# A change to a kernel

A Trainium2 kernel in raw Bass. Each change is traced through the code before it is run; then its result is given, and at the end why.

## The inputs

From the reference program:

~~~python
kernel_name = 'mk_metaformer_d4_conv_nhwc128_r4_5825f9'
~~~

The reference program's inputs, by name, type and shape:

~~~text
x: float32 [32, 16, 16, 32]
L0_conv_w_qkv: float32 [32, 384]
L0_conv_w_out: float32 [128, 32]
L0_conv_b_out: float32 [32]
L0_conv_ln_scale: float32 [32]
L0_ffn_sigma: float32 [16]
L0_ffn_phi: float32 [1024, 16]
L0_ffn_M_u: float32 [4, 3, 32, 32]
L0_ffn_M_phi_plus: float32 [4, 16, 32, 32]
L0_ffn_M_phi_minus: float32 [4, 16, 32, 32]
L0_ffn_log_weights: float32 [4]
L0_ffn_gumbel: float32 [4]
L1_conv_Wa1: float32 [32, 16]
L1_conv_ba1: float32 [16]
L1_conv_Wa2: float32 [32, 16]
L1_conv_ba2: float32 [16]
L1_conv_Wb1: float32 [32, 16]
L1_conv_bb1: float32 [16]
L1_conv_Wb2: float32 [32, 16]
L1_conv_bb2: float32 [16]
L1_conv_ln2_g: float32 [16]
L1_conv_ln2_b: float32 [16]
L1_conv_Wg: float32 [32, 32]
L1_conv_bg: float32 [32]
L1_conv_Wz: float32 [16, 32]
L1_conv_bz: float32 [32]
L1_ffn_W: float32 [32, 32]
L1_ffn_V: float32 [32, 32]
L1_ffn_gamma: float32 [32]
L1_ffn_beta: float32 [32]
L2_conv_W: float32 [9, 32, 32]
L2_ffn_gate_w: float32 [16, 32]
L2_ffn_gate_b: float32 [16]
L2_ffn_weight1: float32 [16, 33, 128]
L2_ffn_weight2: float32 [16, 129, 32]
L3_conv_W: float32 [9, 32, 32]
L3_ffn_W: float32 [32, 32]
L3_ffn_V: float32 [32, 32]
L3_ffn_gamma: float32 [32]
L3_ffn_beta: float32 [32]
~~~

## The kernel

This version passes the check below. Parts that the changes do not touch are left out, as marked.

~~~python
from contextlib import ExitStack
import concourse.bass as bass
from concourse import mybir
F32 = mybir.dt.float32
I32 = mybir.dt.int32
ALU = mybir.AluOpType
ACT = mybir.ActivationFunctionType
AX = mybir.AxisListType.X
P = 128
B, H, W, C = 32, 16, 16, 32
T = H * W
NQ = P // C
G = B // NQ
NT = T // NQ
CH = 4
BANK = G * T // CH
QH = NT // CH
TC = T // CH
HEADS, DH = 4, 32
KF = 16
FRACS = 4
AR = 3
CT = 16
E, HID, TOPK = 16, 128, 8
TAPS = 9
LN_CONV, LN_TOK = 1e-6, 1e-5
BUSY = {2: 2, 3: 2, 4: 1, 5: 1, 7: 0}
BUSY_ROW, BUSY_START, BUSY_BACK = 1, 3, 1
BUSY_EXPERTS = (4, 1, 2, 1, 4)
WX_EARLY = [0, 2]
FILT_FROM = 5
ACT_BD = 3
RES = 8
PASS = T // RES
HALF = G // 2
STEPS = 18
STRIP_Q, NQ_STRIPS, R_NORMS = 2, 2, [2, 5, 7]
BUSY_BN = (3, 1, 2)
SETTLED = 2.0 ** -20
CONSTS = [("centre", P), ("mean32", P), ("ident", P), ("quarter", P), ("ones", 1), ("par16", 8)]
W_ATTN = [("wv_t", P), ("wo_bd", P), ("wk", NQ * P), ("wq", NQ * P), ("bout", 1), ("lnsc", 1)]
W_STU = [("phi_cols", T), ("sigma", 1), ("lw", FRACS), ("gum", FRACS)]
W_LATE = [("wa", P), ("wb", P), ("wg", P), ("ab_bias", 4 * CT), ("bg", 1), ("wz", 8 * C), ("wz_rows", P), ("g2", 1),
          ("b2", 1), ("bz", 1),
          ("rwt0", P), ("rvt0", P), ("rgam0", 1), ("rbet0", 1), ("band0", 3 * P),
          ("rwt1", P), ("rvt1", P), ("rgam1", 1), ("rbet1", 1), ("band1", 3 * P),
          ("gwc", NQ * E), ("gb", 1), ("w2b", E)]
def width(parts):
    return sum(n for _, n in parts)
def build(nc, force_steps=False, **d):
    x, out = d["x"], d["out"]
    with ExitStack() as ctx:
        def sb(name, shape, dt=F32):
            return ctx.enter_context(nc.sbuf_tensor(name, shape, dt))
        def sem(name):
            return ctx.enter_context(nc.semaphore(name))
        xQ = sb("xQ", [P, G, T])
        xR = sb("xR", [P, NT, B])
        xN = xR[:, :, :].rearrange("p (g k) c -> p g k c", g=G)
        xn = sb("xn", [P, G * T])
        xnQ = xn[:, :].rearrange("p (g t) -> p g t", g=G)
        xnH = xR[:, :, :].rearrange("p t b -> p (t b)").rearrange("p (h g w) -> p h g w", h=H, g=G)
        sq = sb("sq", [P, 2, BANK])
        lnv = sb("lnv", [P, 2, BANK])
        rs = sb("rs", [P, 2, BANK])
        attn_scratch = sb("attn_scratch", [P, 9216])
        N_FILT, N_RAW, N_TOEP = (AR + T) * C, FRACS * C * C, (T + T // 2 + T // 4 + T // 8) * C
        arena = sb("arena", [P, N_FILT + N_RAW + N_TOEP])
        bank = ctx.enter_context(nc.psum_tensor("bank", [P, 8, BANK], F32))
        def pack(name, parts):
            tile = sb("sb_" + name, [P, width(parts)])
            at, cols = 0, {}
            for part, n in parts:
                cols[part] = tile[:, at:at + n]
                at += n
            return tile, cols
        consts, c_ = pack("consts", CONSTS)
        centre = c_["centre"]
        mean32 = c_["mean32"]
        ident, ones, quarter = c_["ident"], c_["ones"], c_["quarter"]
        par16 = c_["par16"]
        w_attn, c_ = pack("w_attn", W_ATTN)
        wq = c_["wq"].rearrange("p (q n) -> p q n", q=NQ)
        wk = c_["wk"].rearrange("p (q n) -> p q n", q=NQ)
        wv_t, wo_bd, bout, lnsc = c_["wv_t"], c_["wo_bd"], c_["bout"], c_["lnsc"]
        wvo = sb("wvo", [P, NQ, P])
# ... lines 87 to 94 left out
        SEG_T = [T, T // 2, T // 4, T // 8]
        SEG_AT = [0, T, T + T // 2, T + T // 2 + T // 4]
        toep = arena[:, N_FILT + N_RAW:].rearrange("p (t e) -> p t e", e=C)
        N_DIFF = (2 * QH - 1) * 4 * C
        diff12, diff32 = (arena[:, n * N_DIFF:(n + 1) * N_DIFF].rearrange("p (t e) -> p t e", e=C) for n in range(2))
        x01 = arena[:, 2 * N_DIFF:2 * N_DIFF + QH * B]
        both = arena[:, 2 * N_DIFF + QH * B:2 * N_DIFF + 2 * QH * B]
# ... lines 102 to 116 left out
        def S(name):
            if name not in s:
                s[name] = sem(name)
            return s[name]
        def chunkQ(a, j):
            return a[:, 2 * j:2 * j + 2, :]
        def tokens(a, j):
            return a[:, :, TC * j:TC * j + TC]
        def by_batch(a):
            return a.rearrange("p (g t) -> p g t", g=G)
        def flat(a, j):
            return a[:, j * BANK:(j + 1) * BANK]
        xQf = xQ[:, :, :].rearrange("p g t -> p (g t)")
        xRf = xR[:, :, :].rearrange("p t b -> p (t b)")
        LN_TRI, LN_RNN = 3, 4
        def grid_cols(a, k):
            return a.rearrange("p (n j) -> p n j", j=W)[:, :, 4 * k:4 * k + 4]
        LN_EPS = [LN_CONV, LN_TOK, LN_TOK, LN_CONV, LN_TOK, LN_CONV, LN_TOK, LN_CONV, LN_TOK]
        def var_bank(i):
            return (4 if i // CH == LN_TRI else 6) + i % 2
        def ln_centre(pe, i, src):
            pe.matmul(bank[:, i % CH, :], centre, src, start=True, stop=True).then_inc(S("ln_centred"), 1)
        def ln_spread(pe, i):
            pe.wait_ge(S("ln_squared"), i + 1)
            if i >= 2:
                pe.wait_ge(S("ln_logged"), i - 1)
            pe.matmul(bank[:, var_bank(i), :], mean32, sq[:, i % 2, :], start=True, stop=True)\
                .then_inc(S("ln_var"), 1)
        def ln_pe(pe, k, src, ready, centre_of=ln_centre):
            ready(0)
            centre_of(pe, CH * k, src(0))
            for j in range(CH):
                if j + 1 < CH:
                    ready(j + 1)
                    centre_of(pe, CH * k + j + 1, src(j + 1))
                ln_spread(pe, CH * k + j)
        def ln_centre_r(pe, i, src):
            q = i % CH
            for r in range(NQ):
                last = pe.matmul(bank[C * r:C * r + C, q, :], centre[:, C * q:C * q + C], src[:, :, r:T:NQ],
                                 start=True, stop=True)
            last.then_inc(S("ln_centred"), 1)
        def ln_pe_r(pe, k, src, ready):
            def ready_at(q):
                if q == 0:
                    ready()
                if q >= STRIP_Q:
                    pe.wait_ge(S("strips"), NQ_STRIPS * R_NORMS.index(k) + q - STRIP_Q + 1)
            def centre_of(pe, i, s):
                if i % CH >= STRIP_Q:
                    ln_centre(pe, i, strips[:, i % CH - STRIP_Q, :])
                else:
                    ln_centre_r(pe, i, s)
            ln_pe(pe, k, lambda q: src, ready_at, centre_of)
        strips = attn_scratch[:, 0:NQ_STRIPS * BANK].rearrange("p (k n) -> p k n", n=BANK)
        def copy_strips(dve, src):
            for q in range(STRIP_Q, NQ):
                for r in range(NQ):
                    last = dve.tensor_copy(by_batch(strips[C * r:C * r + C, q - STRIP_Q, :]),
                                           src[C * q:C * q + C, :, r:T:NQ])
                last.then_inc(S("strips"), 1)
        def ln_apply_r(dve, q, i):
            dve.tensor_tensor(xn[:, :].rearrange("p (n g q) -> p q g n", g=G, q=NQ)[:, q], by_batch(bank[:, q, :]),
                              by_batch(rs[:, i % 2, :]), ALU.mult).then_inc(S("ln_applied"), 1)
        def ln_square(act, i):
            act.wait_ge(S("ln_centred"), i + 1)
            if i >= 2:
                act.wait_ge(S("ln_var"), i - 1)
            act.activation(sq[:, i % 2, :], bank[:, i % CH, :], ACT.Square).then_inc(S("ln_squared"), 1)
        def ln_rstd(act, i):
            act.wait_ge(S("ln_var"), i + 1)
            if i >= 2:
                act.wait_ge(S("ln_rstd"), i - 1)
            act.activation(lnv[:, i % 2, :], bank[:, var_bank(i), :], ACT.Ln, bias=LN_EPS[i // CH])\
                .then_inc(S("ln_logged"), 1)
            act.wait_ge(S("ln_logged"), i + 1)
            if i >= 2:
                act.wait_ge(S("ln_applied"), i - 1)
            act.activation(rs[:, i % 2, :], lnv[:, i % 2, :], ACT.Exp, scale=-0.5).then_inc(S("ln_rstd"), 1)
        def ln_act(act, k):
            ln_square(act, CH * k)
            for j in range(CH):
                if j + 1 < CH:
                    ln_square(act, CH * k + j + 1)
                ln_rstd(act, CH * k + j)
        def ln_dve(dve, k, apply=None):
            for j in range(CH):
                i = CH * k + j
                dve.wait_ge(S("ln_rstd"), i + 1)
                if apply is None:
                    dve.tensor_tensor(flat(xn, j), bank[:, j, :], rs[:, i % 2, :], ALU.mult)\
                        .then_inc(S("ln_applied"), 1)
                else:
                    apply(j, i)
        at = [0, attn_scratch]
        def cut(n):
            at[0] += n
            assert at[0] <= (9216 if at[1] is attn_scratch else 24000)
            return at[1][:, at[0] - n:at[0]]
        def buf(n, k=2):
            return cut(n * k).rearrange("p (k n) -> p k n", k=k)
# ... lines 218 to 233 left out
        U = CH * NQ
        XM_END = 12288
# ... lines 236 to 239 left out
        assert at[0] == XM_END
        xmQ = by_batch(xm)
        a_in = cut(1024)
        b_in = cut(1024)
# ... lines 244 to 261 left out
        at[0] = XM_END
        carry = cut(H * 6 * B).rearrange("p (h w b) -> p h w b", h=H, w=6)
        at[0] = 0
        lg = cut(1024).rearrange("p (j t) -> p j t", j=4)
# ... lines 266 to 278 left out
        def filter_turn(i, part):
            n = 2 * (i - FILT_FROM) + part
            return [n] if 0 <= n < C // 2 else []
        def back(j, q, r):
            return xQ[C * q:C * q + C, :, TC * j + r:TC * j + TC:NQ]
        def before(h, r):
            return y_[:, h, RES - 1, 0:PASS, :] if r == 0 else y_[:, h, r - 1, 1:PASS + 1, :]
        xsQ = by_batch(xRf)
        def state_sum(i, r):
            at_r = [a[:, :, r:T:RES].rearrange("p (h g) n -> p h g n", h=2) for a in ([xsQ, xnQ][i], xQ)]
            return at_r[0], at_r[1], y_[:, :, r, 1:PASS + 1, :].rearrange("p h n g -> p h g n")
        def store(engine, qs):
            for half in range(2):
                engine.wait_ge(S("out_rows"), half + 1)
                gs = slice(G // 2 * half, G // 2 * half + G // 2)
                for q in qs:
                    engine.dma_start(out.rearrange("(g q) h w c -> q (h w) g c", q=NQ)[q]
                                     .rearrange("(r k) g c -> r g k c", k=8)[:, gs],
                                     xN[C * q:C * q + C, gs, :, :]).then_inc(S("stored"), 16)
# ... lines 298 to 303 left out
            def load(name, dst, src):
                sp.dma_start(dst, src).then_inc(S(name), 16)
# ... lines 306 to 325 left out
        def _(pool):
            n = [0]
            def link(ins):
                n[0] += 1
                ins.then_inc(S("pool_step"), 1)
                pool.wait_ge(S("pool_step"), n[0])
# ... lines 332 to 335 left out
            def q_normalise(u):
                pool.wait_ge(S("q_weight"), u + 1)
                if u >= 3:
                    pool.wait_ge(S("attn_ps"), u - 2)
                link(pool.tensor_tensor(qn[:, u % 3, :], qe[:, u % 2, :], qw[:, u % 2, :], ALU.mult))
                pool.sem_inc(S("q_norm"), 1)
# ... lines 342 to 358 left out
            def add_states(i):
                pool.wait_ge(S("x_early"), RES * (i + 1))
                pool.wait_ge(S("verdict"), i + 1)
                by_steps = pool.value_load(unsettled[0:1, i:i + 1], min_val=0, max_val=1)
                with pool.If(by_steps != 0):
                    pool.wait_ge(S("y_final"), i + 1)
                    for r in range(RES):
                        pool.tensor_tensor(*state_sum(i, r), ALU.add).then_inc(S(f"x_again{i}"), 1)
                        pool.wait_ge(S(f"x_again{i}"), r + 1)
                pool.sem_inc(S(f"x_rnn{i}"), 1)
            pool.wait_ge(S("x_tri"), CH)
            link(pool.memset(carry[:, :, 0, :], 0.0))
            link(pool.memset(carry[:, :, 5, :], 0.0))
            pool.sem_inc(S("edges"), 1)
            add_states(0)
            add_states(1)
        @block.tensor
        def _(pe):
            mm = pe.matmul
            def full(ps, lhsT, rhs):
                return mm(ps, lhsT, rhs, start=True, stop=True)
            def keep_busy(n, k, cols=BANK):
                for _ in range(n):
                    full(bank[:, k, 0:cols], ident, consts[:, 0:cols])
            pe.wait_ge(S("wvo_zero"), 1)
            for _ in range(BUSY_START):
                full(bank[:, 4, :], wvo[:, 0, :], wvo[:, :, :])
            pe.wait_ge(S("consts_in"), 16)
            ln_pe(pe, 0, ln_src[0], lambda j: pe.wait_ge(S("xq_in"), j + 1))
            def filters(m):
                if m == 0:
                    pe.wait_ge(S("phi_cols"), 1)
                    pe.wait_ge(S("wm_seg"), 1)
                else:
                    pe.wait_ge(S("filt_sb"), m)
                for e in (2 * m, 2 * m + 1):
                    last = full(bank[:, 1, (e % 2) * T:(e % 2 + 1) * T],
                                wm_raw.rearrange("p f (d e) -> p (f d) e", e=C)[:, :, e], phi_cols)
                last.then_inc(S("filt_ps"), 1)
            pe.wait_ge(S("w_attn_in"), 16)
            pe.wait_ge(S("ln_logged"), CH)
            full(bank[:, 6, 0:P], wv_t, wo_bd).then_inc(S("wvo_ps"), 1)
            def attn_proj(u):
                j, q = divmod(u, NQ)
                pe.wait_ge(S("ln_applied"), j + 1)
                if u == 0:
                    pe.wait_ge(S("ln_applied"), CH)
                    pe.wait_ge(S("wvo"), 1)
                if u >= 2:
                    pe.wait_ge(S("k_exp"), u - 1)
                full(bank[:, 5 * (u % 2), :], wk[:, q, :], flat(xn, j)).then_inc(S("k_ps"), 1)
                if u >= 1:
                    pe.wait_ge(S("q_shift"), u)
                full(bank[:, 2, :], wq[:, q, :], flat(xn, j)).then_inc(S("q_ps"), 1)
                if u >= 1:
                    pe.wait_ge(S("v_sb"), u)
                for i in range(4):
                    last = full(bank[:, 4, i * P:(i + 1) * P], xn[:, j * BANK + i * P:j * BANK + (i + 1) * P],
                                wvo[:, q, :])
                last.then_inc(S("v_ps"), 1)
            def attn_mid(u):
                pe.wait_ge(S("k_exp"), u + 1)
                if u >= 1:
                    pe.wait_ge(S("k_rows"), u)
                for i in range(4):
                    last = pe.transpose(bank[:, 3, i * P:(i + 1) * P], kE[:, u % 2, i * P:(i + 1) * P], ident)
                last.then_inc(S("k_tr"), 1)
            def attn_ctx(u):
                pe.wait_ge(S("k_rows"), u + 1)
                pe.wait_ge(S("v_sb"), u + 1)
                if u >= 1:
                    pe.wait_ge(S("ctx_sb"), u)
                for g in range(2):
                    for h in range(2):
                        i = 2 * g + h
                        last = mm(bank[:, 6, g * P:(g + 1) * P], kN[:, u % 2, i * P:(i + 1) * P],
                                  vo[:, u % 2, i * P:(i + 1) * P], start=(h == 0), stop=(h == 1))
                last.then_inc(S("ctx_ps"), 1)
            def attn_out(u):
                j, q = divmod(u, NQ)
                pe.wait_ge(S("ctx_sb"), u + 1)
                pe.wait_ge(S("q_norm"), u + 1)
                if j >= 1:
                    pe.wait_ge(S("attn_y"), j)
                for g in range(2):
                    last = full(bank[C * q:C * q + C, 7, g * T:(g + 1) * T], cwt[:, u % 3, g, :],
                                qn[:, u % 3, g * T:(g + 1) * T])
                last.then_inc(S("attn_ps"), 1)
# ... lines 447 to 459 left out
            def attention_done(j):
                pe.wait_ge(S("filt_sb"), C // 2)
                pe.wait_ge(S("attn_y"), [1, 2, CH, CH][j])
            ln_pe(pe, 1, ln_src[1], attention_done)
            keep_busy(BUSY[2], 4)
            ln_pe_r(pe, 2, xQ, lambda: pe.wait_ge(S("x_attn"), CH))
            pe.wait_ge(S("ln_applied"), 3 * CH)
            def lag(seg, m):
                return toep[:, SEG_AT[seg] + 4 * m:SEG_AT[seg] + 4 * m + 4, :]
            def onto(k, lo, hi, lhs, cols, at, start=False, stop=False, **kw):
                return mm(bank[:, k, lo * B:hi * B], lhs, cols[:, at * B:(at + hi - lo) * B], start=start, stop=stop, **kw)
            for seg, lo, hi in ((3, 0, 8), (2, 8, 16), (1, 16, 32)):
                pe.wait_ge(S(f"toep{seg}_in"), 16 * NQ)
                for m in range(hi):
                    t0 = max(lo, m)
                    last = onto(4 + lo // 16, t0 % 16, t0 % 16 + hi - t0, lag(seg, m), xn, t0 - m,
                                start=(m == 0 and seg != 2), stop=(m == hi - 1), skip_group_check=(seg >= 2))
                if hi % 16 == 0:
                    last.then_inc(S("stu_ps"), 1)
            pe.wait_ge(S("toep0_in"), 16 * NQ)
            pe.wait_ge(S("stu_halves"), 3)
            for n, m in enumerate([QH] + [m for m in range(1, 2 * QH) if m != QH]):
                lo, hi = max(0, m - QH), min(QH, m)
                last = onto(3, lo, hi, lag(0, m + QH), x01, lo + QH - m, start=(n == 0), stop=(n == 2 * QH - 2))
            last.then_inc(S("both_ps"), 1)
            for k, first, diff in ((6, 2 * QH, diff12), (7, 3 * QH, diff32)):
                for m in range(first - QH):
                    lo = max(0, m + 2 * QH - first)
                    onto(k, lo, QH, lag(0, m), xn, first + lo - m, start=(m == 0))
                    for j, bk, m_centre, m_spread in ((0, 6, 4, 8), (1, 7, 2, 6), (2, 7, 14, 18)):
                        if k == bk and m == m_centre:
                            pe.wait_ge(S("x_stu"), j + 1)
                            ln_centre(pe, CH * LN_TRI + j, tokens(xQ, j))
                        if k == bk and m == m_spread:
                            ln_spread(pe, CH * LN_TRI + j)
                for m in range(1, 2 * QH):
                    lo, hi = max(0, m - QH), min(QH, m)
                    onto(k, lo, hi, diff[:, 4 * (m - 1):4 * m, :], xn, (QH if k == 6 else 0) + lo + QH - m)
                pe.wait_ge(S("both_sb"), 1)
                mm(bank[:, k, :], ident, both, start=False, stop=True).then_inc(S("stu_ps"), 1)
            keep_busy(BUSY[3], 6)
            pe.wait_ge(S("x_stu"), CH)
            ln_centre(pe, CH * LN_TRI + CH - 1, tokens(xQ, CH - 1))
            ln_spread(pe, CH * LN_TRI + CH - 1)
            pe.wait_ge(S("w_late_in"), 16)
            pe.wait_ge(S("ln_applied"), 4 * CH)
            for k in range(2):
                for m in range(16):
                    cols = (xnH[:, m, :, :].rearrange("p g w -> p (g w)") if k == 0
                            else xmQ.rearrange("p g (h w) -> p (g h) w", w=W)[:, :, m])
                    last = full(bank[:, 4 * k + m // 4, (m % 4) * P:(m % 4 + 1) * P], cols, [wa, wb][k])
                    if m % 8 == 7:
                        last.then_inc(S("ab_ps"), 1)
            pe.wait_ge(S("a_pre"), 1)
            for j in range(CH):
                last = full(bank[:, j, :], wg, flat(xm, j))
            last.then_inc(S("gate_ps"), 1)
            pe.wait_ge(S("b_pre"), 1)
            pe.wait_ge(S("a_bd"), 2)
            pe.wait_ge(S("b_s"), 1)
            pe.wait_ge(S("b_zero"), 1)
            for m in range(64):
                at, part = m // 8, m % 8 // 2
                last = mm(bank[C * part:C * part + C, 4 + at // 4, (at % 4) * P:(at % 4 + 1) * P], b_s[:, m, :],
                          a_bd[:, m, :, :], start=(m % 2 == 0), stop=(m % 2 == 1))
                if m % 32 == 31:
                    last.then_inc(S("z_cols"), 1)
            for m in range(8):
                pe.wait_ge(S("z_cols_sb"), m // 4 + 1)
                last = pe.transpose(bank[:, 4 + m // 4, (m % 4) * P:(m % 4 + 1) * P], z_cols[:, m * P:(m + 1) * P], ident)
            last.then_inc(S("z_ps"), 1)
            full(bank[:, 6, 0:1], wz_rows, b2).then_inc(S("bz_ps"), 1)
            pe.wait_ge(S("z_n"), 1)
            pe.wait_ge(S("bz2"), 1)
            for m in range(8):
                last = pe.transpose(bank[:, 6 + m // 4, (m % 4) * P:(m % 4 + 1) * P], zn[:, m * P:(m + 1) * P],
                                    ident)
            last.then_inc(S("z_tr"), 1)
            pe.wait_ge(S("z_t"), 1)
            pe.wait_ge(S("wz_g"), 1)
            pe.wait_ge(S("gate"), 1)
            for jj in range(16):
                for q in range(NQ):
                    last = full(bank[C * q:C * q + C, jj // 4, (jj % 4) * P:(jj % 4 + 1) * P], wz[:, jj % 8, :],
                                zT[:, (2 * q + jj // 8) * P:(2 * q + jj // 8 + 1) * P])
                if jj % 4 == 3:
                    last.then_inc(S("tri_ps"), 1)
            ln_pe(pe, LN_RNN, ln_src[LN_RNN], lambda k: pe.wait_ge(S("x_tri"), k + 1))
            def wx(i, k, j):
                pe.wait_ge(S("ln_applied"), CH * k + j + 1)
                full(bank[:, j, :], rwt[i], flat([xn, xm][i], j)).then_inc(S("wx_ps"), 1)
            def rnn(i, k):
                for j in range(WX_EARLY[i], CH):
                    wx(i, k, j)
                keep_busy(BUSY_BN[0], 7)
                pe.wait_ge(S("bn_mean_in"), i + 1)
                full(bank[:, 4, 0:1], quarter, mv[:, 0:1]).then_inc(S("bn_mean"), 1)
                keep_busy(BUSY_BN[1], 7)
                pe.wait_ge(S("bn_var_in"), i + 1)
                full(bank[:, 5, 0:1], quarter, rst[:, 2:3]).then_inc(S("bn_var"), 1)
                keep_busy(BUSY_BN[2], 7)
                def place(s, h):
                    return bank[:, 4 + h + 2 * (s % 2), 0:PASS * HALF]
                def drive(s, h):
                    mm(place(s, h), ident, z_[:, h, s % RES, :, :], start=True, stop=False)
                pe.wait_ge(S("bn_v"), i + 1)
                pe.wait_ge(S("y_guess"), i + 1)
                pe.wait_ge(S("z_in"), RES * i + 1)
                for h in range(2):
                    drive(0, h)
                for s_ in range(STEPS):
                    for h in range(2):
                        if s_ > 0:
                            pe.wait_ge(S(f"step_y{i}{h}"), s_)
                        mm(place(s_, h), rvt[i], before(h, s_ % RES), start=False, stop=True)\
                            .then_inc(S(f"step_ps{i}{h}"), 1)
                        if s_ + 1 < STEPS:
                            if s_ + 1 < RES:
                                pe.wait_ge(S("z_in"), RES * i + s_ + 2)
                            drive(s_ + 1, h)
                pe.wait_ge(S("settled_rows"), i + 1)
                full(bank[0:1, 0, 0:1], moved[:, 1:2], ones[:, 0:1]).then_inc(S("settled_sum"), 1)
                if i == 0:
                    keep_busy(BUSY[5], 4)
                pe.wait_ge(S("verdict"), i + 1)
                by_steps = pe.value_load(unsettled[0:1, i:i + 1], min_val=0, max_val=1)
                with pe.If(by_steps != 0):
                    with pe.Fori(0, PASS) as n8:
                        for r in range(RES):
                            mm(bank[:, 6 + r % 2, 0:G], ident, z_[:, :, r, bass.ds(n8, 1), :], start=True, stop=False)
                            pe.wait_ge(S(f"y_step{i}"), n8 * RES + (r + 1))
                            y_at = y_[:, :, RES - 1, bass.ds(n8, 1), :] if r == 0 else y_[:, :, r - 1, bass.ds(n8 + 1, 1), :]
                            mm(bank[:, 6 + r % 2, 0:G], rvt[i], y_at, start=False, stop=True).then_inc(S(f"v_step{i}"), 1)
            def scan(i, k):
                if i == 0:
                    ln_pe_r(pe, k, xsQ, lambda: pe.wait_ge(S("x_rnn0"), 1))
                else:
                    ln_pe_r(pe, k, xQ, lambda: pe.wait_ge(S("x_moe"), CH))
                def rows_back(j, rs_):
                    for r in rs_:
                        for q in range(NQ):
                            last = full(bank[C * q:C * q + C, j, r * P:(r + 1) * P], ident[:, C * r:C * r + C],
                                        carry[:, 4 * j:4 * j + 4, 1:5, q:B:NQ])
                    if rs_[-1] == NQ - 1:
                        last.then_inc(S("back_ps"), 1)
                def centre_next(j):
                    pe.wait_ge(S("x_back"), CH * i + j + 1)
                    ln_centre(pe, CH * (k + 1) + j, tokens(xQ, j))
                for h in range(1, H):
                    pe.wait_ge(S("row_done"), H * i + h)
                    for w in range(3):
                        last = mm(bank[:, 4 + h % 2, 0:P], band[i][:, w, :], carry[:, h - 1, w:w + 4, :],
                                  start=(w == 0), stop=(w == 2))
                    last.then_inc(S("row_ps"), 1)
                    j, turn = h // 4 - 1, h % 4
                    if j >= 0 and turn < 2:
                        rows_back(j, (2 * turn, 2 * turn + 1))
                    elif j >= 0 and turn == 3:
                        centre_next(j)
                    elif j >= 1:
                        ln_spread(pe, CH * (k + 1) + j - 1)
                    else:
                        keep_busy(BUSY_ROW, 3, P)
                pe.wait_ge(S("row_done"), H * (i + 1))
                rows_back(CH - 1, range(NQ))
                ln_spread(pe, CH * (k + 1) + 2)
                centre_next(3)
                if i == 0:
                    keep_busy(BUSY_BACK, 4)
                else:
                    wx(1, k + 1, 0)
                ln_spread(pe, CH * (k + 1) + 3)
                if i == 1:
                    wx(1, k + 1, 1)
            def experts():
                pe.wait_ge(S("ln_applied"), CH * 7)
                for j in range(4):
                    for gg in range(2):
                        last = full(bank[64 * gg:64 * gg + 64, 4 + j // 2, (j % 2) * T:(j % 2 + 1) * T],
                                    gwc, xmQ[:, 2 * j + gg, :])
                last.then_inc(S("gate_l"), 1)
                pe.wait_ge(S("ln_applied"), CH * 7)
                for g in range(G):
                    for h in range(2):
                        m = 2 * g + h
                        last = pe.transpose(bank[:, m // 4, (m % 4) * P:(m % 4 + 1) * P],
                                            xmQ[:, g, h * P:(h + 1) * P], ident)
                last.then_inc(S("xtok_ps"), 1)
                keep_busy(BUSY_EXPERTS[0], 7)
                for half in range(2):
                    for j in (2 * half, 2 * half + 1):
                        pe.wait_ge(S("pm"), j + 1)
                        for h in range(2):
                            m = 2 * j + h
                            last = pe.transpose(bank[:, 6 + half, (m % 4) * P:(m % 4 + 1) * P],
                                                pm[:, j, h * P:(h + 1) * P], ident)
                    last.then_inc(S("pmt_ps"), 1)
                    pe.wait_ge(S("xtok"), 1)
                    keep_busy(BUSY_EXPERTS[1], 3)
                    pe.wait_ge(S("pmt"), half + 1)
                    for g in range(4 * half, 4 * half + 4):
                        for h in range(2):
                            last = mm(bank[:, 0, g * 64:(g + 1) * 64], xtok[:, g, h, :],
                                      pmt[:, g // 2, h, 64 * (g % 2):64 * (g % 2) + 64], start=(h == 0), stop=(h == 1))
                last.then_inc(S("pool_ps"), 1)
                keep_busy(BUSY_EXPERTS[2], 3)
                pe.wait_ge(S("pooled"), 1)
                pe.wait_ge(S("w_moe"), 32)
                for e in range(E):
                    last = full(bank[:, 1, e * B:(e + 1) * B], w1[:, e, :], pool_[0:C + 1, e, :])
                last.then_inc(S("hid_ps"), 1)
                keep_busy(BUSY_EXPERTS[3], 3)
                pe.wait_ge(S("hid"), 1)
                for e in range(E):
                    last = full(bank[0:C, 2, e * B:(e + 1) * B], w2[:, e, :], hid[:, e, :])
                last.then_inc(S("eo_ps"), 1)
                keep_busy(BUSY_EXPERTS[4], 3)
                pe.wait_ge(S("eo_bd"), 1)
                for g in range(G):
                    last = full(bank[:, 4 + g // 2, (g % 2) * T:(g % 2 + 1) * T],
                                moD[:, g // 2, 4 * (g % 2):4 * (g % 2) + 4, :], pm[:, g // 2, :])
                    if g % 2:
                        last.then_inc(S("moe_ps"), 1)
# ... lines 683 to 690 left out
            def link(ins):
                n[0] += 1
                ins.then_inc(S("act_step"), 1)
                act.wait_ge(S("act_step"), n[0])
            def lnexp():
                act.preload_act_table_set("natural_log_exp_and_others")
# ... lines 697 to 711 left out
            def a_k(u):
                act.wait_ge(S("k_max"), u + 1)
                if u >= 2:
                    act.wait_ge(S("k_tr"), u - 1)
                for g in range(2):
                    last = act.activation(kE[:, u % 2, g * T:(g + 1) * T], bank[:, 5 * (u % 2), g * T:(g + 1) * T], ACT.Exp,
                                          bias=nkm[:, 2 * u + g:2 * u + g + 1],
                                          accum_out=kz[:, 2 * u + g:2 * u + g + 1])
                last.then_inc(S("k_exp"), 1)
            def a_v(u):
                act.wait_ge(S("v_ps"), u + 1)
                if u >= 2:
                    act.wait_ge(S("ctx_ps"), u - 1)
                act.activation(vo[:, u % 2, :], bank[:, 4, :], ACT.Copy).then_inc(S("v_sb"), 1)
            def a_q(u):
                act.wait_ge(S("q_shift"), u + 1)
                if u >= 2:
                    act.wait_ge(S("q_norm"), u - 1)
                act.activation(qe[:, u % 2, :], qs[:, u % 2, :], ACT.Exp).then_inc(S("q_exp"), 1)
            def a_kn(u):
                act.wait_ge(S("k_tr"), u + 1)
                if u >= 2:
                    act.wait_ge(S("ctx_ps"), u - 1)
                act.activation(kN[:, u % 2, :], bank[:, 3, :], ACT.Copy).then_inc(S("k_rows"), 1)
            def a_y(j):
                act.wait_ge(S("attn_ps"), NQ * (j + 1))
                act.activation(flat(yb, j), bank[:, 7, :], ACT.Identity, bias=bout).then_inc(S("attn_y"), 1)
            def a_filters(m):
                act.wait_ge(S("filt_ps"), m + 1)
                act.activation(filt[:, AR:, 2 * m:2 * m + 2].rearrange("p t e -> p e t"),
                               bank[:, 1, :].rearrange("p (e t) -> p e t", e=2), ACT.Copy).then_inc(S("filt_sb"), 1)
# ... lines 743 to 769 left out
            def sigmoids():
                act.preload_act_table_set("sigmoid_and_others")
# ... lines 772 to 825 left out
            def ln_rows(k):
                for j in range(CH):
                    ln_square(act, CH * k + j)
                    ln_rstd(act, CH * k + j)
# ... lines 830 to 850 left out
        def _(dve):
            n = [0]
            def link(ins):
                n[0] += 1
                ins.then_inc(S("dve_step"), 1)
                dve.wait_ge(S("dve_step"), n[0])
# ... lines 857 to 863 left out
            link(dve.tensor_tensor(fw[:, 0, :], lw, gum, ALU.add))
            dve.tensor_reduce(out=fw[:, 2, 0:1], in_=fw[:, 0, :], axis=AX, op=ALU.max, negate=True).then_inc(S("fw_z"), 1)
            dve.wait_ge(S("fw_exp"), 1)
            link(dve.reciprocal(fw[:, 2, 2:3], fw[:, 2, 1:2]))
# ... lines 868 to 876 left out
            def v_k(u):
                dve.wait_ge(S("k_ps"), u + 1)
                dve.tensor_reduce(out=nkm[:, 2 * u:2 * u + 2],
                                  in_=bank[:, 5 * (u % 2), :].rearrange("p (g t) -> p g t", g=2),
                                  axis=AX, op=ALU.max, negate=True).then_inc(S("k_max"), 1)
            def v_q(u):
                dve.wait_ge(S("q_ps"), u + 1)
                link(dve.tensor_reduce(out=qm[:, u % 2, :], in_=bank[:, 2, :].rearrange("p (k r) -> p k r", r=32),
                                       axis=AX, op=ALU.max, negate=True, apply_transpose=True))
                link(dve.transpose(qb[:, u % 2, :].rearrange("p (k r) -> p k r", r=32),
                                   qm[:, u % 2, :].rearrange("p (k o) -> p k o", o=1).to_broadcast([P, 16, 32])))
                if u >= 2:
                    dve.wait_ge(S("q_exp"), u - 1)
                dve.tensor_tensor(qs[:, u % 2, :], bank[:, 2, :], qb[:, u % 2, :], ALU.add).then_inc(S("q_shift"), 1)
            def v_qw(u):
                dve.wait_ge(S("q_exp"), u + 1)
                link(dve.tensor_reduce(out=qz[:, u % 2, :], in_=qe[:, u % 2, :].rearrange("p (k r) -> p k r", r=32),
                                       axis=AX, op=ALU.add, apply_transpose=True))
                link(dve.reciprocal(qrz[:, u % 2, :], qz[:, u % 2, :]))
                if u >= 2:
                    dve.wait_ge(S("q_norm"), u - 1)
                dve.transpose(qw[:, u % 2, :].rearrange("p (k r) -> p k r", r=32),
                              qrz[:, u % 2, :].rearrange("p (k o) -> p k o", o=1).to_broadcast([P, 16, 32]))\
                    .then_inc(S("q_weight"), 1)
            def v_ctx(u):
                link(dve.reciprocal(rkz[:, 2 * u:2 * u + 2], kz[:, 2 * u:2 * u + 2]))
                dve.wait_ge(S("ctx_ps"), u + 1)
                if u >= 3:
                    dve.wait_ge(S("attn_ps"), u - 2)
                rz = rkz[:, 2 * u:2 * u + 2].rearrange("p (g o) -> p g o", o=1).to_broadcast([P, 2, C])
                heads = bank[:, 6, 0:2 * P].rearrange("p (g h c) -> p g h c", g=2, h=HEADS)
                for h in range(HEADS):
                    rows = slice(C * h, C * h + C)
                    last = dve.tensor_tensor(cwt[rows, u % 3, :, :], heads[rows, :, h, :], rz[rows], ALU.mult)
                last.then_inc(S("ctx_sb"), 1)
            for i in range(U + 2):
                if i < U:
                    v_k(i)
                    v_q(i)
                if 0 <= i - 1 < U:
                    v_qw(i - 1)
                if 0 <= i - 2 < U:
                    v_ctx(i - 2)
            def attn_apply(j, i):
                dve.tensor_tensor(flat(xn, j), bank[:, j, :], rs[:, i % 2, :], ALU.mult).then_inc(S("ln_applied"), 1)
                dve.wait_ge(S("ln_applied"), i + 1)
                dve.scalar_tensor_tensor(out=flat(xQf, j), in0=flat(xn, j), scalar=lnsc,
                                         in1=flat(xQf, j), op0=ALU.mult, op1=ALU.add).then_inc(S("x_attn"), 1)
            ln_dve(dve, 1, attn_apply)
            dve.wait_ge(S("x_attn"), CH)
            copy_strips(dve, xQ)
            ln_dve(dve, 2, lambda q, i: ln_apply_r(dve, q, i))
            dve.wait_ge(S("toep0_in"), 16 * NQ)
            dve.wait_ge(S("ln_applied"), 3 * CH)
            dve.tensor_tensor(x01, xn[:, 0:QH * B], xn[:, QH * B:2 * QH * B], ALU.add).then_inc(S("stu_halves"), 1)
            a1, a2, a3 = (toep[:, 4 * m:4 * (m + 2 * QH - 1), :] for m in (1, 1 + QH, 1 + 2 * QH))
            dve.tensor_tensor(diff12, a1, a2, ALU.subtract).then_inc(S("stu_halves"), 1)
            dve.tensor_tensor(diff32, a3, a2, ALU.subtract).then_inc(S("stu_halves"), 1)
            def add_stu(j):
                dve.wait_ge(S("stu_ps"), j + 1)
                stu = bank[:, 4 + j, :].rearrange("p (t b) -> p t b", b=B)
                for q in range(NQ):
                    for r in range(NQ):
                        xs = back(j, q, r)
                        last = dve.tensor_tensor(xs, stu[C * r:C * r + C, :, q:B:NQ].rearrange("p t g -> p g t"), xs,
                                                 ALU.add)
                last.then_inc(S("x_stu"), 1)
            def twice(j, i):
                h4 = xnH[:, 4 * j:4 * j + 4, :, :].rearrange("p h g w -> p g h w")
                for out_ in (tokens(xmQ, j).rearrange("p g (h w) -> p g h w", w=W), h4):
                    last = dve.tensor_tensor(out_, bank[:, j, :].rearrange("p (g h w) -> p g h w", g=G, w=W),
                                             rs[:, i % 2, :].rearrange("p (g h w) -> p g h w", g=G, w=W), ALU.mult)
                last.then_inc(S("ln_applied"), 1)
            def normalise(j):
                dve.wait_ge(S("ln_rstd"), CH * LN_TRI + j + 1)
                twice(j, CH * LN_TRI + j)
            add_stu(0)
            add_stu(1)
            normalise(0)
            normalise(1)
            add_stu(2)
            normalise(2)
            add_stu(3)
            normalise(3)
            dve.wait_ge(S("w_late_in"), 16)
            for k in range(2):
                if k:
                    dve.wait_ge(S("a_in"), 1)
                pre4 = ab_pre.rearrange("p (m n) -> p m n", n=2 * CT)
                for half in range(2):
                    dve.wait_ge(S("ab_ps"), 2 * k + half + 1)
                    first = 4 * k + 2 * half
                    last = dve.tensor_tensor(pre4[:, 32 * half:32 * half + 32, :],
                                             bank[:, first:first + 2, :].rearrange("p k (m n) -> p (k m) n", n=2 * CT),
                                             ab_bias[:, k:k + 1, :].to_broadcast([P, 32, 2 * CT]), ALU.add)
                last.then_inc(S(["a_pre", "b_pre"][k]), 1)
                dve.wait_ge(S(["a_pre", "b_pre"][k]), 1)
                dve.tensor_tensor((b_in if k else a_in).rearrange("p (m c) -> p m c", c=CT), pre4[:, :, 0:CT], pre4[:, :, CT:2 * CT],
                                  ALU.mult).then_inc(S(["a_in", "b_in"][k]), 1)
            dve.wait_ge(S("a_s"), 1)
            for g in range(ACT_BD, 8):
# ... lines 978 to 999 left out
            def add_triangle(k):
                dve.wait_ge(S("tri_ps"), k + 1)
                up, ga, xc = (grid_cols(a, k) for a in (upd, gate, xQf))
                link(dve.scalar_tensor_tensor(out=up, in0=bank[:, k, :].rearrange("p (j n) -> p n j", j=4),
                                              scalar=bz2[:, :], in1=ga, op0=ALU.add, op1=ALU.mult))
                dve.tensor_tensor(xc, xc, up, ALU.add).then_inc(S("x_tri"), 1)
            def normalise_cols(k):
                n = CH * LN_RNN + k
                dve.wait_ge(S("ln_rstd"), n + 1)
                dve.tensor_tensor(flat(xn, k), bank[:, k, :], rs[:, n % 2, :], ALU.mult).then_inc(S("ln_applied"), 1)
            for k in range(4):
                add_triangle(k)
            for k in range(4):
                normalise_cols(k)
            def rnn(i, k):
# ... lines 1015 to 1035 left out
                for r in range(RES):
                    for h in range(2):
                        if i == 0:
                            wx_r = bank[:, r // 4:CH:2, :].rearrange("p k (g n w) -> p n k g w", g=G, w=4)[:, :, :, HALF * h:HALF * h + HALF, r % 4]
                            z_r = z_[:, h, r, :, :].rearrange("p (n k) g -> p n k g", k=2)
                        else:
                            wx_r = bank[:, 0:CH, :].rearrange("p k (g n r) -> p k n g r", g=G, r=RES)[:, :, :, HALF * h:HALF * h + HALF, r]
                            z_r = z_[:, h, r, :, :].rearrange("p (k n) g -> p k n g", k=CH)
# ... lines 1044 to 1055 left out
                link(dve.tensor_reduce(out=moved[:, 0:1], in_=y_old.rearrange("p h n g -> p (h n g)"), axis=AX, op=ALU.max,
                                       apply_absolute_value=True))
                dve.tensor_scalar(moved[:, 1:2], moved[:, 0:1], -1.0 if force_steps else SETTLED, None,
                                  ALU.is_le).then_inc(S("settled_rows"), 1)
                dve.tensor_tensor(*state_sum(i, last - 1), ALU.add).then_inc(S("x_early"), 1)
# ... lines 1061 to 1064 left out
            def scan(i, k):
                if i == 0:
                    dve.wait_ge(S("x_rnn0"), 1)
                else:
                    dve.wait_ge(S("x_moe"), CH)
                copy_strips(dve, [xsQ, xQ][i])
                ln_dve(dve, k, lambda q, n: ln_apply_r(dve, q, n))
                dve.wait_ge(S("edges"), 1)
                dve.wait_ge(S("ln_applied"), CH * (k + 1))
                dve.tensor_copy(carry[:, 0, 1:5, :], xn[:, 0:P].rearrange("p (w b) -> p w b", b=B)).then_inc(S("row_done"), 1)
                def add_back(j):
                    dve.wait_ge(S("back_ps"), CH * i + j + 1)
                    xo, xi = (tokens(a, j).rearrange("p g (n r) -> p g n r", r=NQ) for a in (xQ, [xsQ, xQ][i]))
                    dve.tensor_tensor(xo, bank[:, j, :].rearrange("p (r n g) -> p g n r", r=NQ, g=G), xi, ALU.add)\
                        .then_inc(S("x_back"), 1)
                def normalise(j):
                    n = CH * (k + 1) + j
                    dve.wait_ge(S("ln_rstd"), n + 1)
                    dve.tensor_tensor([tokens(xmQ, j), by_batch(flat(xm, j))][i], by_batch(bank[:, j, :]),
                                      by_batch(rs[:, n % 2, :]), ALU.mult)\
                        .then_inc(S("ln_applied"), 1)
                for h in range(1, H):
                    dve.wait_ge(S("row_ps"), (H - 1) * i + h)
                    dve.scalar_tensor_tensor(out=carry[:, h, 1:5, :],
                                             in0=bank[:, 4 + h % 2, 0:P].rearrange("p (w b) -> p w b", b=B), scalar=0.0,
                                             in1=xn[:, h * P:(h + 1) * P].rearrange("p (w b) -> p w b", b=B),
                                             op0=ALU.max, op1=ALU.add).then_inc(S("row_done"), 1)
                    if h in (5, 9, 13):
# ... lines 1093 to 1099 left out
            def experts():
                dve.wait_ge(S("gate_l"), 1)
                link(dve.tensor_scalar(lg.rearrange("p j t -> p (j t)"), bank[:, 4:6, :].rearrange("p k n -> p (k n)"), gb, None, ALU.add))
                for j in range(4):
                    dve.tensor_reduce(out=mo[:, j:j + 1], in_=lg[:, j, :], axis=AX, op=ALU.max, negate=True)\
                        .then_inc(S("moe_max"), 1)
                for j in range(4):
                    dve.wait_ge(S("moe_exp"), j + 1)
                    link(dve.reciprocal(mo[:, 8 + j:9 + j], mo[:, 4 + j:5 + j]))
                    link(dve.tensor_scalar(ex[:, j, :], ex[:, j, :], mo[:, 8 + j:9 + j], None, ALU.mult))
                    link(dve.max(mo[:, 16 + 8 * j:24 + 8 * j], ex[:, j, :]))
                    link(dve.match_replace(out=rep[:, j, :], in_to_replace=mo[:, 16 + 8 * j:24 + 8 * j],
                                           in_values=ex[:, j, :], imm_value=0.0))
                    dve.tensor_tensor(pm[:, j, :], ex[:, j, :], rep[:, j, :], ALU.subtract).then_inc(S("pm"), 1)
                dve.wait_ge(S("pmt_ps"), 2)
                dve.wait_ge(S("pmt"), 1)
                dve.tensor_copy(pmt[:, 2:4].rearrange("p j h n -> p (j h n)"), bank[:, 7, :]).then_inc(S("pmt"), 1)
                dve.memset(pool_[32:33, :, :], 1.0)
                dve.wait_ge(S("pool_ps"), 1)
                pp = bank[:, 0, :].rearrange("p (g m) -> p g m", g=G)
                for q in range(NQ):
                    last = dve.tensor_copy(pool_[0:C, :, q:B:NQ].rearrange("p e g -> p g e"),
                                           pp[C * q:C * q + C, :, E * q:E * q + E])
                last.then_inc(S("pooled"), 1)
                dve.wait_ge(S("eo_ps"), 1)
                link(dve.tensor_tensor(moT[0:C, :].rearrange("p (b e) -> p b e", e=E),
                                       bank[0:C, 2, :].rearrange("p (e b) -> p b e", e=E),
                                       w2b.rearrange("p (o e) -> p o e", o=1).to_broadcast([C, B, E]), ALU.add))
                for gg in range(2):
                    for qp in range(2):
                        m4 = moT[0:C, :].rearrange("p (j n r) -> p j n r", j=4, r=32)[:, :, 2 * gg + qp, :]
                        last = dve.transpose(moB[64 * gg + 32 * qp:64 * gg + 32 * qp + 32, :, :], m4)
                link(last)
                for m in range(8):
                    last = dve.tensor_scalar(moD[:, :, m, :], moB[:, :, :], par16[:, m:m + 1], None, ALU.mult)
                last.then_inc(S("eo_bd"), 1)
                for j in range(CH):
                    dve.wait_ge(S("moe_ps"), j + 1)
                    dve.tensor_tensor(flat(xQf, j), flat(xQf, j), bank[:, 4 + j, :], ALU.add).then_inc(S("x_moe"), 1)
# ... lines 1139 to 1149 left out
def lay_out(x, **w):
# ... lines 1151 to 1153 left out
    def blocks(m, n=NQ):
        r, c = m.shape
        out = np.zeros((n * r, n * c), f)
        for q in range(n):
            out[q * r:(q + 1) * r, q * c:(q + 1) * c] = m
        return out
    def by_block(m):
        out = np.zeros((NQ, C, NQ, m.shape[-1]), f)
        for q in range(NQ):
            out[q, :, q] = m[q] if m.ndim == 3 else m
        return out.reshape(P, -1)
    def rows(v, n=P):
        return np.tile(v.reshape(1, -1), (n, 1))
    def column(v):
        return np.tile(v.reshape(-1, 1), (P // v.size, 1))
    def padded(m):
        return np.concatenate([m, np.zeros((P - m.shape[0], m.shape[1]), f)])
    def gather(parts, table):
        for name, n in parts:
            assert table[name].shape == (P, n), (name, table[name].shape)
        return np.ascontiguousarray(np.concatenate([table[n] for n, _ in parts], axis=1))
    eye = np.eye(P, dtype=f)
    mean = blocks(np.full((C, C), 1.0 / C, f))
    consts = {"centre": blocks(np.eye(C, dtype=f) - f(1.0 / C)), "mean32": mean, "ident": eye,
              "quarter": np.tile(np.eye(C, dtype=f) / NQ, (NQ, NQ)), "ones": np.ones((P, 1), f),
              "par16": np.kron(np.eye(8, dtype=f), np.ones((16, 1), f))}
    qkv = w["L0_conv_w_qkv"]
    attn = {"wv_t": np.tile(qkv[:, 2 * P:].T, (1, NQ)),
# ... lines 1182 to 1192 left out
    phi[64:64 + AR, 0:AR] = np.eye(AR, dtype=f)
    stu = {"phi_cols": phi, "sigma": sigma, "lw": rows(w["L0_ffn_log_weights"]), "gum": rows(w["L0_ffn_gumbel"])}
    t = {k[len("L1_conv_"):]: v for k, v in w.items() if k.startswith("L1_conv_")}
    late = {"wa": blocks(np.concatenate([t["Wa1"], t["Wa2"]], axis=1)),
            "wb": blocks(np.concatenate([t["Wb1"], t["Wb2"]], axis=1)), "wg": blocks(t["Wg"]),
            "ab_bias": rows(np.concatenate([t["ba1"], t["ba2"], t["bb1"], t["bb2"]])), "bg": column(t["bg"]),
            "wz": blocks(t["Wz"], 8), "wz_rows": padded(np.tile(t["Wz"], (1, NQ))), "g2": column(t["ln2_g"]),
# ... lines 1200 to 1213 left out
    return {"x": np.asarray(x), "consts": gather(CONSTS, consts), "w_attn": gather(W_ATTN, attn),
            "w_stu": gather(W_STU, stu), "w_spec": spec.reshape(P, -1), "w_late": gather(W_LATE, late),
            "w1": w["L2_ffn_weight1"], "w2": w["L2_ffn_weight2"]}
def kernel(**inputs):
# ... lines 1218 to 1220 left out
    from concourse.bass_utils import run_bass_kernel_spmd as _run
    nc = _bacc.Bacc("TRN2", target_bir_lowering=False, num_devices=1)
    arrays, args = {}, {}
    for name, a in lay_out(**inputs).items():
        arrays[f"in_{name}"] = _np.ascontiguousarray(a)
        args[name] = nc.dram_tensor(f"in_{name}", a.shape, _mybir.dt.from_np(a.dtype), kind="ExternalInput").ap()
    args["out"] = nc.dram_tensor("out_0", (B, H, W, C), _mybir.dt.float32, kind="ExternalOutput").ap()
    build(nc, **args)
    r = _run(nc, [arrays], core_ids=[0])
    return r.results[0]["out_0"]
~~~

## The check

Each version is built for the chip and then run in the instruction-level simulator with its race detector on. The run must end, and the outputs must be finite and agree with the reference within bounds. A version can fail by a data race, a semaphore race, a deadlock, NaN or inf, wrong values, a read of memory that it has not written, or a refusal by the build. The simulator fills memory that was never written with NaN and refuses most reads of bytes that still belong to an earlier tile.

## Change 1, to the kernel above

~~~diff
--- before.py
+++ after.py
@@ -24,7 +24,8 @@
 E, HID, TOPK = 16, 128, 8
 TAPS = 9
 LN_CONV, LN_TOK = 1e-6, 1e-5
-BUSY = {2: 2, 3: 2, 4: 1, 5: 1, 7: 0}
+BUSY = {2: 2, 3: 6, 4: 1, 5: 1, 7: 0}
+BUSY_ATTN, BUSY_TRI, BUSY_SCAN, BUSY_LOGITS = 4, (3, 4, 6, 1), 3, 2
 BUSY_ROW, BUSY_START, BUSY_BACK = 1, 3, 1
 BUSY_EXPERTS = (4, 1, 2, 1, 4)
 WX_EARLY = [0, 2]
@@ -176,7 +177,7 @@
                                            src[C * q:C * q + C, :, r:T:NQ])
                 last.then_inc(S("strips"), 1)
         def ln_apply_r(dve, q, i):
-            dve.tensor_tensor(xn[:, :].rearrange("p (n g q) -> p q g n", g=G, q=NQ)[:, q], by_batch(bank[:, q, :]),
+            dve.tensor_tensor(xn[:, :].rearrange("p (n q g) -> p q g n", g=G, q=NQ)[:, q], by_batch(bank[:, q, :]),
                               by_batch(rs[:, i % 2, :]), ALU.mult).then_inc(S("ln_applied"), 1)
         def ln_square(act, i):
             act.wait_ge(S("ln_centred"), i + 1)
@@ -398,6 +399,7 @@
             pe.wait_ge(S("w_attn_in"), 16)
             pe.wait_ge(S("ln_logged"), CH)
             full(bank[:, 6, 0:P], wv_t, wo_bd).then_inc(S("wvo_ps"), 1)
+            keep_busy(BUSY_ATTN, 5)
             def attn_proj(u):
                 j, q = divmod(u, NQ)
                 pe.wait_ge(S("ln_applied"), j + 1)
@@ -500,7 +502,9 @@
             keep_busy(BUSY[3], 6)
             pe.wait_ge(S("x_stu"), CH)
             ln_centre(pe, CH * LN_TRI + CH - 1, tokens(xQ, CH - 1))
+            keep_busy(1, 6)
             ln_spread(pe, CH * LN_TRI + CH - 1)
+            keep_busy(BUSY_TRI[0], 6)
             pe.wait_ge(S("w_late_in"), 16)
             pe.wait_ge(S("ln_applied"), 4 * CH)
             for k in range(2):
@@ -515,6 +519,7 @@
                 last = full(bank[:, j, :], wg, flat(xm, j))
             last.then_inc(S("gate_ps"), 1)
             pe.wait_ge(S("b_pre"), 1)
+            keep_busy(BUSY_TRI[1], 6)
             pe.wait_ge(S("a_bd"), 2)
             pe.wait_ge(S("b_s"), 1)
             pe.wait_ge(S("b_zero"), 1)
@@ -529,12 +534,14 @@
                 last = pe.transpose(bank[:, 4 + m // 4, (m % 4) * P:(m % 4 + 1) * P], z_cols[:, m * P:(m + 1) * P], ident)
             last.then_inc(S("z_ps"), 1)
             full(bank[:, 6, 0:1], wz_rows, b2).then_inc(S("bz_ps"), 1)
+            keep_busy(BUSY_TRI[2], 7)
             pe.wait_ge(S("z_n"), 1)
             pe.wait_ge(S("bz2"), 1)
             for m in range(8):
                 last = pe.transpose(bank[:, 6 + m // 4, (m % 4) * P:(m % 4 + 1) * P], zn[:, m * P:(m + 1) * P],
                                     ident)
             last.then_inc(S("z_tr"), 1)
+            keep_busy(BUSY_TRI[3], 4)
             pe.wait_ge(S("z_t"), 1)
             pe.wait_ge(S("wz_g"), 1)
             pe.wait_ge(S("gate"), 1)
@@ -595,11 +602,12 @@
                     ln_pe_r(pe, k, xsQ, lambda: pe.wait_ge(S("x_rnn0"), 1))
                 else:
                     ln_pe_r(pe, k, xQ, lambda: pe.wait_ge(S("x_moe"), CH))
+                keep_busy(BUSY_SCAN, 4)
                 def rows_back(j, rs_):
                     for r in rs_:
                         for q in range(NQ):
                             last = full(bank[C * q:C * q + C, j, r * P:(r + 1) * P], ident[:, C * r:C * r + C],
-                                        carry[:, 4 * j:4 * j + 4, 1:5, q:B:NQ])
+                                        carry[:, 4 * j:4 * j + 4, 1:5, G * q:G * q + G])
                     if rs_[-1] == NQ - 1:
                         last.then_inc(S("back_ps"), 1)
                 def centre_next(j):
@@ -631,6 +639,8 @@
                 ln_spread(pe, CH * (k + 1) + 3)
                 if i == 1:
                     wx(1, k + 1, 1)
+                else:
+                    keep_busy(BUSY_LOGITS, 4)
             def experts():
                 pe.wait_ge(S("ln_applied"), CH * 7)
                 for j in range(4):
@@ -938,7 +948,7 @@
                 for q in range(NQ):
                     for r in range(NQ):
                         xs = back(j, q, r)
-                        last = dve.tensor_tensor(xs, stu[C * r:C * r + C, :, q:B:NQ].rearrange("p t g -> p g t"), xs,
+                        last = dve.tensor_tensor(xs, stu[C * r:C * r + C, :, G * q:G * q + G].rearrange("p t g -> p g t"), xs,
                                                  ALU.add)
                 last.then_inc(S("x_stu"), 1)
             def twice(j, i):
~~~

### Trace

1. Hunks in order.
- Constants: `BUSY[3]` 2 to 6; new `BUSY_ATTN`=4, `BUSY_TRI`=(3,4,6,1), `BUSY_SCAN`=3, `BUSY_LOGITS`=2.
- `ln_apply_r`: columns of `xn` go from (n g q) to (n q g), on DVE.
- PE: `keep_busy(4, 5)` after `wvo_ps`.
- PE: `keep_busy(1, 6)` between the last triangle centre and spread, `keep_busy(3, 6)` after it.
- PE: `keep_busy(4, 6)` after the `b_pre` wait.
- PE: `keep_busy(6, 7)` after `bz_ps`; `keep_busy(1, 4)` after `z_tr`.
- `scan`: `keep_busy(3, 4)` after `ln_pe_r`; `rows_back` reads `G*q:G*q+G` of `carry`.
- `scan`, i=0: `keep_busy(2, 4)` at the end.
- `add_stu`: reads `G*q:G*q+G` of the bank's batch columns.

2. Legality of the filler. `keep_busy` issues `full(bank[:, k, 0:cols], ident, consts[:, 0:cols])`. `consts` is 4*128+1+8 = 521 columns wide, so 0:512 is inside it. Its load is covered by `pe.wait_ge(S("consts_in"), 16)` before every new call. Output is 512 fp32, one bank. The function is defined at the top of the PE block and the new names are module constants. No semaphore is incremented, so no count shifts. Each filler has `start=True`, which clears written-bits of its whole bank, and it writes all 512 columns; it must therefore never fall into an open group or unread data of that bank.

3. New `xn` order. `(n q g)` has 64*4*8 = 2048 columns. `[:, q]` gives [g, n] with steps 1 and 32; the inputs `by_batch(bank[:, q, :])` and `by_batch(rs[...])` are [8, 64]. Shapes agree. Batch column is now q*8+g instead of g*4+q. First trip q=0 writes columns 32n..32n+7; last q=3 writes 32n+24..32n+31. All 2048 columns are still written.

4. Which readers care about the batch order? `R_NORMS` is [2, 5, 7]. Norm 2 feeds `onto`, which takes whole 32-column token blocks, and `x01`, a sum of whole blocks: order-blind. The result reaches `stu[..., b]`; `add_stu` now takes G*q:G*q+G and adds it to `back(j, q, r)`, partitions C*q, group g. Column q*8+g matches. For j=0, q=1, columns 8..15 go to partitions 32..63, which agrees with step 3.

5. Norms 5 and 7 feed `scan`. `carry[:, 0, 1:5, :]` copies `xn[:, 0:P]` as (w b), and later rows add `xn[:, h*P:(h+1)*P]` in the same form; the band matmul mixes w and not b. `rows_back` takes G*q:G*q+G into partitions C*q, giving 4*4*8 = 128 columns ordered (n g). `add_back` reads `(r n g)`: still right. The rhs steps are 192, 32, 1 within a partition, one dim-0 start.

6. Does any reader remain with q:B:NQ on this layout? `pool_[0:C, :, q:B:NQ]` is on expert columns written and later read as b=4g+q within `experts`, which takes `xmQ`, written by `normalise` and not by `ln_apply_r`. The rnn reads `flat(xn, j)` from `normalise_cols` or `xm`. So the three edits are a complete set among printed lines; parts of `rnn` and `scan` are left out.

7. Bank 5 after `wvo_ps`. The norm-0 variance banks are 6 and 7, its centres 0 to 3, the starting filler bank 4, filters bank 1. First data in bank 5 is `attn_proj(1)`, later on the same PE queue; the Trainium skill's TensorE page has matmuls start and complete in program order. No reader of bank 5 precedes it.

8. Bank 6 in the triangle start. It held stu block 2, read by `add_stu(2)`. In the k=7 loop, m runs 0..31 and at m=14 PE does `pe.wait_ge(S("x_stu"), j + 1)` with j=2, so value 3: that read is over before the six fillers. Could a variance be sitting there instead? `var_bank` gives 4 + i%2 for `LN_TRI`, so the ACT reads are in 4 and 5; the filler between centre 15 (bank 3) and its spread (bank 5) meets nobody. Bank 6's own group closed with `stop=True` before.

9. `keep_busy(4, 6)` follows `b_pre >= 1`. That increment is on the second DVE instruction for k=1, which reads banks first=6, i.e. 6 and 7. Its completion frees bank 6. The next 64 matmuls write banks 4 and 5; `bz_ps` writes bank 6 later in PE order, after the filler. Closed by that wait.

10. `keep_busy(6, 7)` follows `bz_ps`. Should it overwrite bz? No: bz is in bank 6, column 0. Bank 7 was last read under `b_pre`; z columns use 4 + at//4 and their transposes 4 + m//4, at most 5. The zn transposes write 7 afterwards.

11. `keep_busy(1, 4)` follows `z_tr`. Bank 4 held the z transposes. PE has passed `pe.wait_ge(S("z_n"), 1)`, and `zn`, made from both banks, was then transposed. The lines making `zn` are left out, but its being complete needs bank 4 consumed. The next data there is `bn_mean`; `z_t` concerns banks 6 and 7, the triangle products 0 to 3.

12. `keep_busy(3, 4)` in scan. For i=0, step 16 of the recurrence used bank 4, but PE has waited for `settled_rows`, `verdict` and, through `ln_pe_r`, `x_rnn0`. For i=1, bank 4 held the first expert output; `x_moe >= CH` in `ready()` says all four DVE reads, including `bank[:, 4, :]`, completed. Norms 5 and 7 use variance banks 6 and 7. Row matmuls: h=1 in bank 5, h=2 in bank 4, each with `start=(w == 0)` after the fillers.

13. `keep_busy(2, 4)` at the end of scan 0. Row 14 was the last in bank 4; `pe.wait_ge(S("row_done"), H * (i + 1))` = 16 covers its DVE read. The norm-6 spreads use 6 and 7. The gate logits write bank 4 later on PE, and DVE reads them only after `gate_l`.

14. Forecast. Every filler lies in a bank whose last reader is ordered before it by a wait PE already executes, and the batch permutation is matched at both exits, `add_stu` and `rows_back`. The riskiest new access is the bank 4 filler in scan 1 over the expert sums, closed by `pe.wait_ge(S("x_moe"), CH)`; next is the bank 4 filler after `z_tr`, resting on `z_n`. No fault is found, so a pass is expected.

Verdict before the run: it passes the check (chance of passing: 94 in 100).

### Result

The version passed the check. It also gave the right result on a Trainium2 chip.

## Why change 1 passed

A near version failed with a data race:

~~~text
PsumBankConflict: PSUM bank conflict (core 0): DVE READ(bank) and the earlier PE WRITE(bank) both use PSUM bank 6, partitions 0-31, and nothing orders them: the earlier instruction is PE instruction #583 and engine DVE is only synchronized with PE instructions through #577.
Prior Instruction I-1120 :  PE Matmult out=[dt.float32@bank_set+3072:[[4096, 128], [1, 512]]] in=[dt.float32@sb_consts_set:[[521, 128], [1, 512]], dt.float32@sb_consts_set+256:[[521, 128], [1, 128]]] start_tensor_calc=True stop_tensor_calc=True tile_size=(128, 128) tile_position=(0, 0) 
[cut]
~~~

From that version to this one:

~~~diff
--- before.py
+++ after.py
@@ -26,5 +26,5 @@
 LN_CONV, LN_TOK = 1e-6, 1e-5
 BUSY = {2: 2, 3: 6, 4: 1, 5: 1, 7: 0}
-BUSY_ATTN, BUSY_TRI, BUSY_SCAN, BUSY_LOGITS = 4, (3, 2, 1, 6, 1), 3, 2
+BUSY_ATTN, BUSY_TRI, BUSY_SCAN, BUSY_LOGITS = 4, (3, 4, 6, 1), 3, 2
 BUSY_ROW, BUSY_START, BUSY_BACK = 1, 3, 1
 BUSY_EXPERTS = (4, 1, 2, 1, 4)
@@ -49,5 +49,5 @@
 def width(parts):
     return sum(n for _, n in parts)
-def build(nc, force_steps=True, **d):
+def build(nc, force_steps=False, **d):
     x, out = d["x"], d["out"]
     with ExitStack() as ctx:
@@ -519,6 +519,6 @@
                 last = full(bank[:, j, :], wg, flat(xm, j))
             last.then_inc(S("gate_ps"), 1)
+            pe.wait_ge(S("b_pre"), 1)
             keep_busy(BUSY_TRI[1], 6)
-            pe.wait_ge(S("b_pre"), 1)
             pe.wait_ge(S("a_bd"), 2)
             pe.wait_ge(S("b_s"), 1)
@@ -535,5 +535,5 @@
             last.then_inc(S("z_ps"), 1)
             full(bank[:, 6, 0:1], wz_rows, b2).then_inc(S("bz_ps"), 1)
-            keep_busy(BUSY_TRI[3], 7)
+            keep_busy(BUSY_TRI[2], 7)
             pe.wait_ge(S("z_n"), 1)
             pe.wait_ge(S("bz2"), 1)
@@ -542,5 +542,5 @@
                                     ident)
             last.then_inc(S("z_tr"), 1)
-            keep_busy(BUSY_TRI[4], 4)
+            keep_busy(BUSY_TRI[3], 4)
             pe.wait_ge(S("z_t"), 1)
             pe.wait_ge(S("wz_g"), 1)
~~~

The change adds PE writes of throwaway data into live PSUM banks, so each filler must follow the last reader of its bank. The tightest place is `keep_busy(BUSY_TRI[1], 6)`. For k=1, half=1, DVE reads `bank[:, first:first + 2, :]` with first = 4+2 = 6, so banks 6 and 7. That instruction carries the `b_pre` increment, and `pe.wait_ge(S("b_pre"), 1)` stands just above the filler.

The near version had the two lines swapped. Its PE waited only for `a_pre`, issued the four gate products and went straight to the filler. The message shows a PE write at `bank_set+3072`, which is 6*512, bank 6, reading `sb_consts_set` and its offset 256 (`ident`): a filler. DVE was synchronised only through PE #577, the filler was #583. The DVE read is likely the half=1 add of `ab_bias`; the message does not name it.

The rule is the PSUM page's: accesses by two engines to one bank and quadrant must be ordered. The message states the same. By that page the chip raises `PSUM_COLLISION` when two such accesses happen at the same time; the near version on a chip is not run.

The batch reorder holds because `ln_apply_r`, `add_stu` and `rows_back` all changed to column G*q+g.

The trace in hindsight. The forecast was right. Step 9 decided it: it placed the `b_pre` increment on the DVE instruction that reads banks 6 and 7 and put the filler behind that wait, which is exactly what the near version lacked. 

Recounted and holding: `consts` 521 columns; step 16 as the last use of bank 4 in the recurrence; row 14 as the last row in bank 4; the 4*4*8 = 128 columns of `rows_back`.

Step 14 ranked the scan 1 filler as riskiest, while the near run puts the tight spot at step 9. Step 11 rested on left-out lines that make `zn`, and step 6 partly on left-out `rnn` and `scan` lines; the passing run settles both doubts for these inputs.

To carry over. When filler matmuls are added to a PE queue, find the last reader of the target PSUM bank on another engine, and check that PE has already passed a wait that implies that reader has completed before the first filler.
